# A change to a kernel

A Trainium2 kernel in raw Bass. Each change is traced through the code before it is run; then its result is given, and at the end why.

## The inputs

The reference program's inputs, by name, type and shape:

~~~text
L0_attn_x: float32 [16, 512, 128]
L0_attn_ln_g: float32 [128]
L0_attn_ln_b: float32 [128]
L0_attn_Wq: float32 [128, 128]
L0_attn_bq: float32 [128]
L0_attn_Wk: float32 [128, 128]
L0_attn_bk: float32 [128]
L0_attn_Wv: float32 [128, 128]
L0_attn_bv: float32 [128]
L0_attn_Wp: float32 [128, 128]
L0_attn_Wo: float32 [128, 128]
L0_attn_bo: float32 [128]
L0_attn_u_bias: float32 [16, 8]
L0_attn_v_bias: float32 [16, 8]
L0_ffn_k0: bool [256, 512]
L0_ffn_k1: bool [512, 512]
L0_ffn_k2: bool [512, 128]
L0_ffn_s0: float32 []
L0_ffn_s1: float32 []
L0_ffn_s2: float32 []
~~~

## The kernel

This version passes the check below.

~~~python
from contextlib import ExitStack
import concourse.bass as bass
from concourse import mybir
ALU = mybir.AluOpType
ACT = mybir.ActivationFunctionType
F32 = mybir.dt.float32
F32R = mybir.dt.float32r
U8 = mybir.dt.uint8
P = 128
EPS = 1e-5
GROUP = 4
ROWS = 32
BIAS_ROWS = (3, 7)
def attention_mlp(nc, x, consts, wp, pe_t, k0, k1, k2, out):
    B, S, D = x.shape
    H, DH = 16, 8
    assert D == P and H * DH == P and S == 512 and k0.shape[1] == S
    NT = S // P
    UNITS = B * H
    GROUPS = H // GROUP
    F1, F2 = k0.shape[1], k1.shape[1]
    C1, C2 = F1 // P, F2 // P
    SCALE = float(DH) ** -0.5
    PITCH = S + 1
    SHIFT_H = 8
    CONTENT_LAG = 6
    TURN_H = 2 * CONTENT_LAG + 5
    VALUES_H = TURN_H + 1
    N_X = 4
    N_POS = 4
    N_SC = 6
    N_SHIFT = 6
    N_PT = 4
    N_ACT = 3
    shift = nc.dram_tensor("shift", [N_SHIFT, S * PITCH], F32, kind="Internal").ap()
    with ExitStack() as ctx:
        def sb(name, shape, dt=F32):
            return ctx.enter_context(nc.sbuf_tensor(name, shape, dt))
        def psum(name, shape):
            return ctx.enter_context(nc.psum_tensor(name, shape, F32))
        def sem(name):
            return ctx.enter_context(nc.semaphore(name))
        c_sb = sb("c_sb", [P, consts.shape[1]])
        at = [0]
        def const(width):
            at[0] += width
            return c_sb[:, at[0] - width:at[0]]
        id_sb = const(P)
        cols = const(10)
        G, BB, BO, S0, S1, S2, BQ, BK, U, LOW_K = (cols[:, i:i + 1] for i in range(10))
        bv_row = const(D)
        w_sb = {n: const(D) for n in ("q", "k", "v", "o")}
        u_all = const(D).rearrange("p (h d) -> p h d", d=DH)
        v_all = const(D).rearrange("p (h d) -> p h d", d=DH)
        assert at[0] == consts.shape[1]
        bias_q = sb("bias_q", [P, 1])
        biased = sb("biased", [P, H, DH])
        by_bias = sb("by_bias", [P, H])
        col2 = sb("col2", [P, 2])
        w0 = sb("w0", [P, F1], F32R)
        w1 = sb("w1", [P, C1, F2], F32R)
        w2 = sb("w2", [P, C2, D], F32R)
        half_pow = sb("half_pow", [P, NT])
        x_sb = sb("x_sb", [P, N_X, NT, D])
        x1_sb = sb("x1_sb", [P, NT, D])
        z_sb = sb("z_sb", [P, NT, D])
        stats = sb("stats", [P, NT, 6])
        mv = sb("mv", [P, NT, 2])
        var_eps = sb("var_eps", [P, 2, NT])
        rstd = sb("rstd", [P, 2, NT])
        x1_t = sb("x1_t", [P, 2, S], F32R)
        z_t = sb("z_t", [P, S])
        z_q = sb("z_q", [P, S])
        QS = sb("q_stack", [P, GROUPS, S], F32R)
        KS = sb("k_stack", [P, GROUPS, S], F32R)
        q_hl = sb("q_hl", [P, 2, S], F32R)
        k_hl = sb("k_hl", [P, 2, S], F32R)
        PS = sb("p_stack", [P, GROUPS, S], F32R)
        v_sb = sb("v_sb", [P, 2, NT, H, DH + 1])
        pos_sb = sb("pos_sb", [P, N_POS, NT, PITCH])
        sc_sb = sb("sc_sb", [P, N_SC, NT, S])
        nmax = sb("nmax", [P, N_SC, NT])
        pt_sb = sb("pt_sb", [P, N_PT, S])
        o_sb = sb("o_sb", [P, 2, GROUP, P])
        r_sum = sb("r_sum", [P, GROUP, NT])
        heads = sb("heads", [P, NT, H, DH])
        pe_sb = heads[:, :, :, :].rearrange("p t h d -> p (t h d)")
        stage = pt_sb[:, :, :].rearrange("p a c -> p (a c)").bitcast(U8)
        k0_u8 = stage[:, 0:2 * F1].rearrange("p (a n) -> p a n", a=2)
        k1_u8 = stage[:, 2 * F1:2 * F1 + C1 * F2].rearrange("p (a n) -> p a n", a=C1)
        k2_u8 = stage[:, 2 * F1 + C1 * F2:2 * F1 + C1 * F2 + C2 * D].rearrange("p (a n) -> p a n", a=C2)
        act_sb = sb("act_sb", [P, N_ACT, S])
        h1 = sb("h1", [P, C1, 2, S], F32R)
        h2 = sb("h2", [P, C2, 2, S], F32R)
        o_t = z_sb[:, :, :].rearrange("p t d -> p (t d)")
        wp_sb = sc_sb[:, 3, 0, :]
        y_t = sb("y_t", [P, S])
        ps_pos = psum("ps_pos", [P, 2, S])
        ps_con = psum("ps_con", [P, 2, S])
        ps_pt = psum("ps_pt", [P, 2, S])
        ps_av = psum("ps_av", [P, 4, P])
        ps_job = psum("ps_job", [P, S])
        s_c = sem("s_c")
        s_w = sem("s_w")
        s_wb = sem("s_wb")
        s_ones = sem("s_ones")
        s_bias = sem("s_bias")
        s_wf = sem("s_wf")
        s_x = [sem(f"s_x{i}") for i in range(N_X)]
        s_chain = sem("s_chain")
        s_pool = sem("s_pool")
        s_bn = sem("s_bn")
        s_st = sem("s_st")
        s_rstd = sem("s_rstd")
        s_zt = sem("s_zt")
        s_x1, s_z = sem("s_x1n"), sem("s_z")
        s_job = sem("s_job")
        s_jev = sem("s_jev")
        s_hl = sem("s_hl")
        s_fill = sem("s_fill")
        s_qh, s_kh = sem("s_qh"), sem("s_kh")
        s_q = [sem(f"s_q{g}") for g in range(GROUPS)]
        s_k = [sem(f"s_k{g}") for g in range(GROUPS)]
        s_ps = sem("s_ps")
        s_pos, s_con = sem("s_pos"), sem("s_con")
        s_pe = sem("s_pe")
        s_out_w = [sem(f"s_pout{i}") for i in range(N_POS)]
        s_in = [sem(f"s_in{i}") for i in range(N_SC)]
        s_ttr = sem("s_ttr")
        s_sub = sem("s_sub")
        s_pt = sem("s_pt")
        s_exp = sem("s_exp")
        s_av = sem("s_av")
        s_oev = sem("s_oev")
        s_out = sem("s_out")
        ONES = 4
        def wait(eng, s, n):
            if n > 0:
                eng.wait_ge(s, n)
        ORDER = []
        AT = {}
        def add(half, name, b, c=0, many=1):
            AT.setdefault(half, []).append((name, b, c, 0, many))
            for i in range(1, many):
                AT.setdefault(half + i, []).append((name, b, c, i, many))
        EARLY = ((-32, "TZ", 0), (-31, "PG", 0), (-30, "QB", 0), (0, "KB", 0), (1, "PG", 1), (1, "T1", 0),
                 (3, "L0", 0), (4, "PG", 2), (4, "L0", 1), (5, "V", 0), (6, "L0", 2), (7, "PG", 3), (8, "L0", 3))
        FRONT = ((-19, "T1", 0), (-18, "TZ", 0), (-11, "QB", 0), (-9, "V", 0), (-5, "L0", 0), (-3, "L0", 1),
                 (-1, "KB", 0), (0, "L0", 2), (8, "L0", 3))
        MIDDLE = ((9, "L1", 0, 2), (15, "L1", 1, 2), (17, "L1", 2, 2), (24, "L1", 3, 2), (33, "L2", 0, 2),
                  (39, "TO", 0), (44, "TO", 1))
        BACK = ((52, "TO", 2), (54, "TO", 3), (58, "TH", 0), (60, "WO", 0), (62, "TY", 0))
        END = ((46, "TO", 2), (51, "TO", 3), (52, "TH", 0), (53, "WO", 0), (54, "TY", 0))
        for b in range(B):
            for half, name, c, *many in (FRONT if b else EARLY) + MIDDLE + (BACK if b < B - 1 else END):
                add(32 * b + half, name, b, c, *many)
        STATS, NORM_X, NORM_Z = -50, -41, -28
        HALVES = range(-32, 2 * UNITS + 32)
        STEPS = range(-16, UNITS + 16)
        for h in HALVES:
            ORDER += [j[:3] for j in AT.get(h, []) if j[3] == j[4] - 1]
        JOB = {j: i + 1 for i, j in enumerate(ORDER)}
        def parts(h):
            return AT.get(h, [])
        def taken(h):
            return [j[:3] for j in AT.get(h, []) if j[3] == j[4] - 1]
        def job(name, b, c=0):
            return JOB[(name, b, c)] if b >= 0 else 0
        BANK = {("TZ", 0, 0): ps_pt[:, 0, :], ("QB", 0, 0): ps_pt[:, 1, :], ("PG", 0, 0): ps_con[:, 0, :],
                ("PG", 0, 1): ps_con[:, 1, :], ("PG", 0, 2): ps_con[:, 0, :], ("PG", 0, 3): ps_con[:, 1, :]}
        RAW = {("QB", 0, 0): sc_sb[:, 4, 0, :], ("PG", 0, 0): sc_sb[:, 5, 0, :], ("PG", 0, 1): sc_sb[:, 5, 1, :],
               ("PG", 0, 2): sc_sb[:, 5, 2, :], ("PG", 0, 3): sc_sb[:, 5, 3, :]}
        SPLITS = ("T1", "L0", "L1", "QB", "KB")
        ACTS = {}
        for j in ORDER:
            if j[0] in SPLITS and j not in RAW:
                ACTS[j] = len(ACTS)
        def batch_at(h, half):
            b, rest = divmod(h - half, 32)
            return b if rest == 0 and 2 <= b < B else None
        def unit(n, lag):
            return n - lag if 0 <= n - lag < UNITS else None
        def half_of(h, lag):
            k = h - lag
            return divmod(k, 2) if 0 <= k < 2 * UNITS else (None, None)
        def blocks(h, lag):
            u, i = divmod(h - lag, 2)
            return [(v, t) for v, t in ((u - 1, i + 2), (u, i)) if 0 <= v < UNITS]
        def content_end(u):
            return 2 * u + 3 + 2 * CONTENT_LAG
        def score_halves(h):
            return min(max(h + 1, 0), 2 * UNITS + 2)
        def scored(h, lag):
            k = h - lag
            return 0 if k < 0 else min(k + 1, 2) + 2 * max(min(k, 2 * UNITS - 1) - 1, 0) \
                + min(max(k - 2 * UNITS + 1, 0), 2)
        def scale_rows(eng, b, k):
            src, dst = x_sb[:, b % N_X], (x1_sb, z_sb)[k]
            for t in range(NT):
                last = eng.tensor_scalar(dst[:, t, :], src[:, t, :], mv[:, t, 0:1], rstd[:, k, t:t + 1],
                                         ALU.subtract, ALU.mult)
            last.then_inc((s_x1, s_z)[k], 1)
        def chunks(flat):
            return flat.rearrange("(a q c) -> q a c", a=4, q=P // 4)
        block = ctx.enter_context(nc.Block())
        @block.sync
        def _(sp):
            def load_x(b):
                wait(sp, s_out, 16 * (b - N_X + 1))
                sp.dma_start(x_sb[:, b % N_X].rearrange("p t d -> p (t d)"), chunks(x[b].rearrange("s d -> (s d)"))) \
                  .then_inc(s_x[b % N_X], 16)
            load_x(0)
            for dst, src in ((k0_u8, k0), (k1_u8, k1), (k2_u8, k2)):
                sp.dma_start(dst, src.rearrange("(a p) n -> p a n", p=P)).then_inc(s_wb, 16)
            load_x(1)
            for n in STEPS:
                it, slot = n // 16, n % 16
                if it >= 2 and slot == 1:
                    sp.wait_ge(s_jev, job("TY", it - 2))
                    sp.dma_start(chunks(out[it - 2].rearrange("s d -> (s d)")),
                                 x_sb[:, (it - 2) % N_X].rearrange("p t d -> p (t d)")).then_inc(s_out, 16)
                if 0 <= it and it + 2 < B and slot == 4:
                    load_x(it + 2)
                u = unit(n, 1)
                if u is not None:
                    sp.wait_ge(s_pe, score_halves(2 * u + 3))
                    if u >= N_SHIFT:
                        v = u - N_SHIFT
                        sp.wait_ge(s_in[v % N_SC], 16 * (v // N_SC + 1))
                    sp.dma_start(chunks(shift[u % N_SHIFT]),
                                 pos_sb[:, u % N_POS].rearrange("p t c -> p (t c)")) \
                      .then_inc(s_out_w[u % N_POS], 16)
            sp.wait_ge(s_jev, job("TY", B - 1))
            sp.dma_start(chunks(out[B - 1].rearrange("s d -> (s d)")),
                         x_sb[:, (B - 1) % N_X].rearrange("p t d -> p (t d)")).then_inc(s_out, 16)
            sp.wait_ge(s_out, 16 * B)
        @block.gpsimd
        def _(pool):
            done = [0]
            def own(ins):
                done[0] += 1
                ins.then_inc(s_pool, 1)
                pool.wait_ge(s_pool, done[0])
            pool.memset(half_pow[:, :], -0.5).then_inc(s_ones, 1)
            pool.memset(pos_sb[:, :, :, 0:1], 0.0).then_inc(s_ones, 1)
            pool.memset(v_sb[:, :, :, :, DH:DH + 1], 1.0).then_inc(s_ones, 1)
            pool.memset(QS[:, :, :].bitcast(F32), 1.0).then_inc(s_fill, 1)
            pool.memset(KS[:, :, :].bitcast(F32), 0.0).then_inc(s_fill, 1)
            def scales(b):
                pool.wait_ge(s_st, b + 1)
                own(pool.tensor_scalar(var_eps[:, 1, :], mv[:, :, 1], 1.0 + EPS, EPS * EPS, ALU.mult, ALU.add))
                own(pool.tensor_tensor(rstd[:, 1, :], var_eps[:, 1, :], half_pow[:, :], ALU.pow))
                if b < 2:
                    pool.sem_inc(s_rstd, 1)
                own(pool.tensor_scalar(var_eps[:, 0, :], mv[:, :, 1], EPS, None, ALU.add))
                own(pool.tensor_tensor(rstd[:, 0, :], var_eps[:, 0, :], half_pow[:, :], ALU.pow))
                if b < 2:
                    pool.sem_inc(s_rstd, 1)
            def norm(b, k):
                wait(pool, s_job, job(("T1", "TZ")[k], b - 1))
                if k == 1:
                    wait(pool, s_job, job("WO", b - 3))
                scale_rows(pool, b, k)
            def split(name, b, c):
                k = ACTS[(name, b, c)]
                src = act_sb[:, k % N_ACT, :]
                pool.wait_ge(s_jev, job(name, b, c))
                if name in ("QB", "KB"):
                    dst, ready, landed = {"QB": (q_hl, s_qh, s_q), "KB": (k_hl, s_kh, s_k)}[name]
                    wait(pool, landed[GROUPS - 1], 48 * b)
                    own(pool.tensor_copy(dst[:, 0, :], src))
                    pool.tensor_tensor(dst[:, 1, :], src, dst[:, 0, :].bitcast(F32), ALU.subtract).then_inc(s_hl, 1)
                    pool.wait_ge(s_hl, k + 1)
                    pool.sem_inc(ready, 1)
                else:
                    dst, read = {"T1": (x1_t[:, :, :], job("L0", b - 1, C1 - 1)),
                                 "L0": (h1[:, c], job("L1", b - 1, C2 - 1)),
                                 "L1": (h2[:, c], job("L2", b - 1))}[name]
                    wait(pool, s_job, read)
                    own(pool.tensor_copy(dst[:, 0, :], src))
                    pool.tensor_tensor(dst[:, 1, :], src, dst[:, 0, :].bitcast(F32), ALU.subtract) \
                        .then_inc(s_hl, 1)
            def spread(k, stack, hl, thirds, ready, landed):
                b, g = divmod(k, GROUPS)
                if not 0 <= b < B:
                    return
                pool.wait_ge(ready, b + 1)
                if b > 0:
                    pool.wait_ge(s_con, scored(content_end(H * (b - 1) + GROUP * (g + 1) - 1), 2 * CONTENT_LAG))
                for third, part in enumerate(thirds):
                    pool.dma_start(stack[third:P:4, g, :], hl[32 * g:32 * g + 32, part, :]).then_inc(landed[g], 16)
            scales(0)
            pool.wait_ge(s_c, 16)
            for h in HALVES:
                for name, b, c in taken(h):
                    if (name, b, c) in ACTS:
                        split(name, b, c)
                if h % 8 == 0:
                    if h == -8:
                        pool.wait_ge(s_fill, 2)
                    spread(h // 8 + 1, QS, q_hl, (0, 0, 1), s_qh, s_q)
                if h % 8 == 2:
                    spread(h // 8, KS, k_hl, (0, 1, 0), s_kh, s_k)
                if h == 5:
                    scales(1)
                b = batch_at(h, NORM_X)
                if b is not None:
                    scales(b)
                    norm(b, 0)
                b = batch_at(h, NORM_Z)
                if b is not None:
                    norm(b, 1)
        @block.scalar
        def _(act):
            act.wait_ge(s_ones, ONES)
            act.activation(nmax[:, 0, :], half_pow[:, 0:NT], ACT.Identity, bias=0.0, scale=1.0)
            act.dma_start(c_sb[:, :], consts).then_inc(s_c, 16)
            act.dma_start(wp_sb, wp).then_inc(s_w, 16)
            act.dma_start(pe_sb[:, :], pe_t).then_inc(s_w, 16)
            act.wait_ge(s_c, 16)
            def take_job(name, b, c):
                k = job(name, b, c)
                if name in ("V", "TO", "WO", "TY"):
                    return
                act.wait_ge(s_job, k)
                if (name, b, c) == ("TZ", 0, 0):
                    act.activation(z_q[:, :], BANK[(name, b, c)], ACT.Identity, bias=BB, scale=G).then_inc(s_jev, 1)
                    return
                if (name, b, c) in RAW:
                    if name == "PG":
                        act.copy(RAW[(name, b, c)], BANK[(name, b, c)]).then_inc(s_jev, 1)
                        return
                    act.wait_ge(s_bias, 2)
                    act.activation(RAW[(name, b, c)], BANK[(name, b, c)], ACT.Identity, bias=bias_q[:, 0:1],
                                   scale=1.0).then_inc(s_jev, 1)
                    act.activation(z_t[:, :].rearrange("d (a q t) -> d t q a", a=4, t=NT),
                                   BANK[("TZ", 0, 0)].rearrange("d (t q a) -> d t q a", a=4, t=NT),
                                   ACT.Identity, bias=BB, scale=G).then_inc(s_zt, 1)
                    return
                if name in SPLITS:
                    wait(act, s_hl, ACTS[(name, b, c)] - N_ACT + 1)
                    dst = act_sb[:, ACTS[(name, b, c)] % N_ACT, :]
                if name == "T1":
                    last = act.copy(dst, ps_job[:, :])
                elif name == "TH":
                    last = act.copy(o_t, ps_job[:, :])
                elif name == "TZ":
                    last = act.activation(z_q[:, :], ps_job[:, :], ACT.Identity, bias=BB, scale=G)
                elif name in ("QB", "KB"):
                    bias = (bias_q[:, 0:1], BK)[name == "KB"]
                    last = act.activation(dst, ps_job[:, :], ACT.Identity, bias=bias, scale=1.0)
                elif name in ("L0", "L1"):
                    if b == 0:
                        act.wait_ge(s_bias, 3)
                    k = ("L0", "L1").index(name)
                    last = act.activation(dst, ps_job[:, :], ACT.Relu, scale=col2[:, k:k + 1])
                else:
                    wait(act, s_job, job("TY", b - 1))
                    last = act.activation(y_t[:, :], ps_job[:, :], ACT.Identity, bias=BO, scale=S2)
                last.then_inc(s_jev, 1)
            for h in HALVES:
                u, i = half_of(h, SHIFT_H)
                if i == 0:
                    act.wait_ge(s_out_w[u % N_POS], 16 * (u // N_POS + 1))
                    wait(act, s_pt, 2 * (u - N_SC + 1))
                    act.dma_start(sc_sb[:, u % N_SC].rearrange("p t c -> p (t c)"),
                                  chunks(shift[u % N_SHIFT, S:S + S * S])) \
                       .then_inc(s_in[u % N_SC], 16)
                todo = sorted(blocks(h, 0), key=lambda v: v[0] % N_POS)
                if todo:
                    act.wait_ge(s_pos, score_halves(h))
                    for u, t in todo:
                        if t == 0 and u >= N_POS:
                            act.wait_ge(s_out_w[u % N_POS], 16 * (u // N_POS))
                    to = [pos_sb[:, u % N_POS, t, 1:PITCH] for u, t in todo]
                    if len(to) == 2:
                        to = bass.AP(tensor=to[0].tensor, offset=to[0].offset,
                                     ap=[to[0].ap[0], [to[1].offset - to[0].offset, 2], [1, S]])
                        act.copy(to, ps_pos[:, :, :]).then_inc(s_pe, 1)
                    else:
                        act.copy(to[0], ps_pos[:, 0, :]).then_inc(s_pe, 1)
                u, i = half_of(h, TURN_H)
                if u is not None:
                    k = 2 * u + i
                    act.wait_ge(s_pt, k + 1)
                    if k == 0:
                        act.wait_ge(s_wf, 3)
                    wait(act, s_av, k - 1)
                    act.activation(pt_sb[:, 2 * i:2 * i + 2, :], ps_pt[:, :, :], ACT.Exp, scale=-1.0) \
                       .then_inc(s_exp, 1)
                for j in taken(h):
                    take_job(*j)
                for name, b, c in taken(h - 1):
                    if name == "TZ" and b > 0:
                        act.wait_ge(s_jev, job("TZ", b))
                        act.copy(z_t[:, :].rearrange("d (a q t) -> d t q a", a=4, t=NT),
                                 z_q[:, :].rearrange("d (t q a) -> d t q a", a=4, t=NT)).then_inc(s_zt, 1)
        @block.vector
        def _(dve):
            done = [0]
            def own(ins):
                done[0] += 1
                ins.then_inc(s_chain, 1)
                dve.wait_ge(s_chain, done[0])
            dve.memset(ps_av[:, :, :], 0.0).then_inc(s_ones, 1)
            def norm_stats(b, part):
                src = x_sb[:, b % N_X]
                if part == 0:
                    dve.wait_ge(s_x[b % N_X], 16 * (b // N_X + 1))
                    wait(dve, s_x1, b)
                    wait(dve, s_z, b)
                for t in range(2 * part, 2 * part + 2) if part < 2 else ():
                    dve.bn_stats(stats[:, t, :], src[:, t, :]).then_inc(s_bn, 1)
                if part == 2:
                    dve.wait_ge(s_bn, NT * (b + 1))
                    for t in range(NT):
                        last = dve.bn_aggr(mv[:, t, :], stats[:, t, :])
                    last.then_inc(s_st, 1)
            def stack(dst, src, low, ready):
                own(dve.tensor_tensor(dst, src, low.broadcast_to([P, S]), ALU.mult))
                dve.tensor_tensor(dst, src, dst.bitcast(F32), ALU.subtract).then_inc(ready, 1)
            def take_job(name, b, c):
                if name not in ("V", "TO", "WO", "TY"):
                    return
                dve.wait_ge(s_job, job(name, b, c))
                if name == "V":
                    wait(dve, s_av, 2 * H * (b - 1))
                    last = dve.tensor_tensor(
                        v_sb[:, b % 2, :, :, 0:DH],
                        ps_job[:, :].rearrange("p (j h d) -> p j h d", j=NT, d=DH),
                        bv_row.rearrange("p (h d) -> p h d", d=DH).unsqueeze(1)
                        .broadcast_to([P, NT, H, DH]), ALU.add)
                elif name == "TO":
                    four = ps_job[:, :].rearrange("p (h t r) -> p h t r", h=GROUP, t=NT)
                    own(dve.reciprocal(r_sum[:, :, :], four[:, :, :, DH]))
                    last = dve.tensor_tensor(heads[:, :, GROUP * c:GROUP * (c + 1), :].rearrange("p t h d -> p h t d"),
                                             four[:, :, :, 0:DH],
                                             r_sum[:, :, :].unsqueeze(3).broadcast_to([P, GROUP, NT, DH]), ALU.mult)
                elif name == "WO":
                    last = dve.tensor_tensor(y_t[:, :], ps_job[:, :], y_t[:, :], ALU.add)
                else:
                    x_out = x_sb[:, b % N_X].rearrange("p t c -> p (t c)")
                    last = dve.tensor_tensor(x_out, ps_job[:, :], x_out, ALU.add)
                last.then_inc(s_jev, 1)
            for k in range(3):
                norm_stats(0, k)
            dve.wait_ge(s_rstd, 1)
            scale_rows(dve, 0, 1)
            dve.wait_ge(s_c, 16)
            dve.wait_ge(s_w, 32)
            def heads_first(w):
                return w.rearrange("p (h r) -> p h r", r=32)
            w = heads_first(wp_sb)
            own(dve.tensor_tensor(v_all, v_all, u_all, ALU.subtract))
            own(dve.tensor_tensor(biased[:, :, :], w[:, :, 0:4 * DH:4], v_all, ALU.mult))
            own(dve.reduce_sum(by_bias[:, :], biased[:, :, :], axis=mybir.AxisListType.X))
            for r in BIAS_ROWS:
                last = dve.tensor_copy(w[:, :, r], by_bias[:, :])
            last.then_inc(s_bias, 1)
            dve.tensor_tensor(bias_q[:, :], BQ, U, ALU.add).then_inc(s_bias, 1)
            dve.tensor_scalar(col2[:, 0:2], cols[:, 3:5], 2.0, None, ALU.mult).then_inc(s_bias, 1)
            dve.wait_ge(s_wb, 48)
            half0 = y_t[:, :]
            dve.tensor_scalar(w0[:, :], k0_u8[:, 0, :], 2.0, None, ALU.mult)
            own(dve.tensor_scalar(half0, k0_u8[:, 1, :], 2.0, None, ALU.mult))
            dve.tensor_tensor(w0[:, :], w0[:, :].bitcast(F32), half0, ALU.subtract).then_inc(s_wf, 1)
            dve.wait_ge(s_jev, job("PG", 0, 0))
            stack(PS[:, 0, :], RAW[("PG", 0, 0)], LOW_K, s_ps)
            dve.wait_ge(s_jev, job("QB", 0))
            own(dve.tensor_copy(q_hl[:, 0, :], RAW[("QB", 0, 0)]))
            dve.tensor_tensor(q_hl[:, 1, :], RAW[("QB", 0, 0)], q_hl[:, 0, :].bitcast(F32), ALU.subtract) \
               .then_inc(s_qh, 1)
            dve.wait_ge(s_rstd, 2)
            scale_rows(dve, 0, 0)
            for h in HALVES:
                for name, b, c in taken(h):
                    if name == "PG" and c > 0:
                        dve.wait_ge(s_jev, job("PG", 0, c))
                        stack(PS[:, c, :], RAW[("PG", 0, c)], LOW_K, s_ps)
                if 2 <= h < 5:
                    norm_stats(1, h - 2)
                if h == 5:
                    dve.tensor_scalar(w1[:, :, :], k1_u8, 2.0, -1.0, ALU.mult, ALU.add).then_inc(s_wf, 1)
                    dve.tensor_scalar(w2[:, :, :], k2_u8, 2.0, -1.0, ALU.mult, ALU.add).then_inc(s_wf, 1)
                if h == 9:
                    dve.wait_ge(s_rstd, 4)
                    dve.wait_ge(s_job, job("T1", 0))
                    scale_rows(dve, 1, 0)
                    scale_rows(dve, 1, 1)
                o, i = half_of(h - 1, VALUES_H)
                if i == 1 and o % 4 == 3:
                    dve.wait_ge(s_av, 2 * (o + 1))
                    k = o // GROUP
                    if k >= 2:
                        dve.wait_ge(s_job, job("TO", (k - 2) // GROUPS, (k - 2) % GROUPS))
                    dve.tensor_copy(o_sb[:, k % 2, :, :], ps_av[:, :, :]).then_inc(s_oev, 1)
                todo = blocks(h, 2 * CONTENT_LAG)
                before = scored(h - 1, 2 * CONTENT_LAG)
                for k, (m, t) in enumerate(todo):
                    if t == 0:
                        dve.wait_ge(s_in[m % N_SC], 16 * (m // N_SC + 1))
                    dve.wait_ge(s_con, before + k + 1)
                    dve.tensor_tensor_reduce(sc_sb[:, m % N_SC, t, :], ps_con[:, k, :],
                                             sc_sb[:, m % N_SC, t, :], -SCALE, 3.4e38, ALU.add, ALU.min,
                                             nmax[:, m % N_SC, t:t + 1]).then_inc(s_ttr, 1)
                if not todo:
                    for j in taken(h):
                        take_job(*j)
                for k, (m, t) in enumerate(todo):
                    dve.wait_ge(s_ttr, before + k + 1)
                    dve.tensor_scalar(sc_sb[:, m % N_SC, t, :], sc_sb[:, m % N_SC, t, :],
                                      nmax[:, m % N_SC, t:t + 1], None, ALU.subtract).then_inc(s_sub, 1)
                    if k == 0:
                        for j in taken(h):
                            take_job(*j)
                for k in range(3):
                    b = batch_at(h, STATS + k)
                    if b is not None:
                        norm_stats(b, k)
        @block.tensor
        def _(pe):
            pe.wait_ge(s_c, 16)
            pe.wait_ge(s_ones, ONES)
            def job_parts(name, b, c):
                out = BANK.get((name, b, c), ps_job[:, :])
                if name == "QB":
                    return [lambda: pe.matmul(out, w_sb["q"], z_q[:, :], start=True, stop=True)]
                if name in ("KB", "V"):
                    pe.wait_ge(s_zt, b + 1)
                if name == "KB":
                    return [lambda: pe.matmul(out, w_sb["k"], z_t[:, :], start=True, stop=True)]
                if name == "PG":
                    return [lambda: pe.matmul(out, wp_sb[:, c * P:(c + 1) * P], pe_sb[:, :],
                                              start=True, stop=True)]
                if name == "WO":
                    return [lambda: pe.matmul(ps_job[:, :], w_sb["o"], o_t, start=True, stop=True)]
                if name in ("T1", "TZ", "V", "TO", "TH", "TY"):
                    def block(t):
                        dst, cut = out[:, t * P:(t + 1) * P], slice(t * P, (t + 1) * P)
                        if name == "V":
                            return pe.matmul(dst, z_t[:, cut], w_sb["v"], start=True, stop=True)
                        if name == "TO":
                            if t == 0:
                                pe.wait_ge(s_oev, GROUPS * b + c + 1)
                            return pe.transpose(dst, o_sb[:, (GROUPS * b + c) % 2, t, :], id_sb)
                        if name == "TH":
                            return pe.transpose(dst, heads[:, t, :, :].rearrange("p h d -> p (h d)"), id_sb)
                        if name == "TY":
                            return pe.transpose(dst, y_t[:, cut], id_sb)
                        src, ready = ((x1_sb, s_x1), (z_sb, s_z))[name == "TZ"]
                        if t == 0:
                            pe.wait_ge(ready, b + 1)
                        return pe.transpose(dst, src[:, t, :], id_sb)
                    return [lambda t=t: block(t) for t in range(NT)]
                w, src, before = {"L0": (w0, x1_t[:, :, :].unsqueeze(1), [("T1", b, 0)]),
                                  "L1": (w1, h1, [("L0", b, a) for a in range(C1)]),
                                  "L2": (w2, h2, [("L1", b, a) for a in range(C2)])}[name]
                def product(a, hl):
                    if b == 0 and c == 0 and a == 0 and hl == 0:
                        pe.wait_ge(s_wf, {"L0": 1, "L1": 2, "L2": 3}[name])
                    if hl == 0:
                        pe.wait_ge(s_hl, ACTS[before[a]] + 1)
                    lhs = w[:, c * P:(c + 1) * P] if name == "L0" else w[:, a, c * P:(c + 1) * P]
                    return pe.matmul(ps_job[:, :], lhs, src[:, a, hl, :],
                                     start=(a == 0 and hl == 0), stop=(a == len(before) - 1 and hl == 1))
                return [lambda a=a, hl=hl: product(a, hl) for a in range(len(before)) for hl in range(2)]
            banked = [0]
            def do_job(name, b, c, part, many):
                k, todo = job(name, b, c), job_parts(name, b, c)
                first, end = (-(-len(todo) * i // many) for i in (part, part + 1))
                if part == 0 and (name, b, c) not in BANK:
                    wait(pe, s_jev, banked[0])
                    banked[0] = k
                if part == 0 and (name, b, c) in BANK:
                    if name == "PG" and c == 0:
                        pe.wait_ge(s_w, 32)
                    if name == "PG":
                        pe.wait_ge(s_bias, 1)
                        if c >= 2:
                            pe.wait_ge(s_jev, job("PG", 0, c - 2))
                    if name == "QB":
                        pe.wait_ge(s_jev, job("TZ", 0))
                for i in range(first, end):
                    last = todo[i]()
                if end == len(todo):
                    last.then_inc(s_job, 1)
            def at(u):
                h = u % H
                base = 32 * (h % GROUP)
                return slice(base, base + ROWS), h // GROUP
            def positions(u, t, bank, last):
                b, (rows, g) = u // H, at(u)
                if t == 0 and u % GROUP == 0:
                    pe.wait_ge(s_q[g], 48 * (b + 1))
                    pe.wait_ge(s_ps, g + 1 if b == 0 else GROUPS)
                ins = pe.matmul(ps_pos[:, bank, :], QS[rows, g, t * P:(t + 1) * P], PS[rows, g, :],
                                start=True, stop=True)
                if last:
                    ins.then_inc(s_pos, 1)
            def content(u, t, bank, before):
                b, (rows, g) = u // H, at(u)
                if t == 0 and u % GROUP == 0:
                    pe.wait_ge(s_k[g], 48 * (b + 1))
                wait(pe, s_ttr, before)
                pe.matmul(ps_con[:, bank, :], QS[rows, g, t * P:(t + 1) * P], KS[rows, g, :],
                          start=True, stop=True).then_inc(s_con, 1)
            def turn(u, i):
                if i == 0:
                    pe.wait_ge(s_sub, scored(content_end(u) - 1, 2 * CONTENT_LAG) + 1)
                wait(pe, s_exp, 2 * u + i)
                for j in (2 * i, 2 * i + 1):
                    for t in range(NT):
                        last = pe.transpose(ps_pt[:, j % 2, t * P:(t + 1) * P],
                                            sc_sb[:, u % N_SC, t, j * P:(j + 1) * P], id_sb)
                last.then_inc(s_pt, 1)
            def values(u, i):
                b, h = u // H, u % H
                if i == 0:
                    if h == 0:
                        pe.wait_ge(s_jev, job("V", b))
                    if h % 4 == 0:
                        wait(pe, s_oev, u // 4)
                pe.wait_ge(s_exp, 2 * u + i + 1)
                for j in (2 * i, 2 * i + 1):
                    for t in range(NT):
                        last = pe.matmul(ps_av[32 * t:32 * t + DH + 1, h % 4, :], v_sb[:, b % 2, j, h, :],
                                         pt_sb[:, j, t * P:(t + 1) * P], start=(j == 0), stop=(j == NT - 1))
                last.then_inc(s_av, 1)
            for half in HALVES:
                pos, con = blocks(half, 0), blocks(half, 2 * CONTENT_LAG)
                bank = {v: k for k, v in enumerate(sorted(pos, key=lambda v: v[0] % N_POS))}
                if pos:
                    wait(pe, s_pe, score_halves(half - 1))
                for k in range(2):
                    if k < len(pos):
                        positions(*pos[k], bank[pos[k]], k == len(pos) - 1)
                    if k < len(con):
                        first = k == 0 and len(blocks(half - 1, 2 * CONTENT_LAG)) == 2
                        content(*con[k], k, scored(half - 1, 2 * CONTENT_LAG) - first)
                u, i = half_of(half, TURN_H)
                if u is not None:
                    turn(u, i)
                for j in parts(half):
                    do_job(*j)
                u, i = half_of(half, VALUES_H)
                if u is not None:
                    values(u, i)
def kernel(**inputs):
    import numpy as np
    import concourse.bacc as bacc
    from concourse.bass_utils import run_bass_kernel_spmd
    D, S, H, DH = 128, 512, 16, 8
    GR = H // GROUP
    def spread(a):
        a = np.asarray(a)
        lead = a.shape[:-1]
        o = np.zeros((*lead, H, 32), a.dtype)
        for piece in range(3):
            o[..., piece::4] = a.reshape(*lead, H, DH)
        return o.reshape(*lead, H * 32)
    pos = np.arange(S, dtype=np.float32)[:, None]
    div = np.exp(np.arange(0, D, 2, dtype=np.float32) * np.float32(-np.log(10000.0) / D)).astype(np.float32)
    ang = (pos * div).astype(np.float32)
    pe = np.stack([np.sin(ang), np.cos(ang)], axis=-1).reshape(S, D).astype(np.float32)
    g = {k[3:]: np.asarray(v) for k, v in inputs.items()}
    def every(a):
        return np.broadcast_to(np.asarray(a).reshape(1, -1), (D, np.asarray(a).size))
    row = np.arange(D) % 32
    low_k = ((row % 4 == 1) | (row == BIAS_ROWS[1])).astype(np.float32).reshape(D, 1)
    vectors = [g["attn_ln_g"], g["attn_ln_b"], g["attn_bo"], every(g["ffn_s0"])[:, 0], every(g["ffn_s1"])[:, 0],
               every(g["ffn_s2"])[:, 0], g["attn_bq"], g["attn_bk"], g["attn_u_bias"]]
    consts = np.concatenate(
        [np.eye(D, dtype=np.float32)] + [v.reshape(D, 1) for v in vectors] + [low_k]
        + [every(g["attn_bv"]), g["attn_Wq"], g["attn_Wk"], g["attn_Wv"], g["attn_Wo"],
           every(g["attn_u_bias"]), every(g["attn_v_bias"])], axis=1)
    data = {
        "x": g["attn_x"], "consts": consts,
        "wp": spread(g["attn_Wp"]), "pe_t": np.ascontiguousarray(pe.T),
        "k0": g["ffn_k0"], "k1": g["ffn_k1"], "k2": g["ffn_k2"],
    }
    nc = bacc.Bacc("TRN2", target_bir_lowering=False, num_devices=1)
    arrays, args = {}, []
    for name, a in data.items():
        a = np.ascontiguousarray(a)
        arrays[f"in_{name}"] = a
        args.append(nc.dram_tensor(f"in_{name}", a.shape, mybir.dt.from_np(a.dtype), kind="ExternalInput").ap())
    out = nc.dram_tensor("out", g["attn_x"].shape, F32, kind="ExternalOutput").ap()
    attention_mlp(nc, *args, out)
    r = run_bass_kernel_spmd(nc, [arrays], core_ids=[0])
    return r.results[0]["out"]
~~~

## The check

Each version is built for the chip and then run in the instruction-level simulator with its race detector on. The run must end, and the outputs must be finite and agree with the reference within bounds. A version can fail by a data race, a semaphore race, a deadlock, NaN or inf, wrong values, a read of memory that it has not written, or a refusal by the build. The simulator fills memory that was never written with NaN and refuses most reads of bytes that still belong to an earlier tile.

## Change 1, to the kernel above

~~~diff
--- before.py
+++ after.py
@@ -124,7 +124,7 @@
         s_ps = sem("s_ps")
         s_pos, s_con = sem("s_pos"), sem("s_con")
         s_pe = sem("s_pe")
-        s_out_w = [sem(f"s_pout{i}") for i in range(N_POS)]
+        s_out_w = [[sem(f"s_pout{i}_{k}") for k in range(2)] for i in range(N_POS)]
         s_in = [sem(f"s_in{i}") for i in range(N_SC)]
         s_ttr = sem("s_ttr")
         s_sub = sem("s_sub")
@@ -209,30 +209,28 @@
                 wait(sp, s_out, 16 * (b - N_X + 1))
                 sp.dma_start(x_sb[:, b % N_X].rearrange("p t d -> p (t d)"), chunks(x[b].rearrange("s d -> (s d)"))) \
                   .then_inc(s_x[b % N_X], 16)
+            def write(u, k):
+                if not 0 <= u < UNITS:
+                    return
+                if u >= N_SHIFT:
+                    v = u - N_SHIFT
+                    sp.wait_ge(s_in[v % N_SC], 16 * (v // N_SC + 1))
+                part = slice(2 * k * PITCH, 2 * (k + 1) * PITCH)
+                sp.dma_start(chunks(shift[u % N_SHIFT])[:, :, part],
+                             pos_sb[:, u % N_POS, 2 * k:2 * k + 2].rearrange("p t c -> p (t c)")) \
+                  .then_inc(s_out_w[u % N_POS][k], 16)
             load_x(0)
             for dst, src in ((k0_u8, k0), (k1_u8, k1), (k2_u8, k2)):
                 sp.dma_start(dst, src.rearrange("(a p) n -> p a n", p=P)).then_inc(s_wb, 16)
             load_x(1)
             for n in STEPS:
                 it, slot = n // 16, n % 16
-                if it >= 2 and slot == 1:
-                    sp.wait_ge(s_jev, job("TY", it - 2))
-                    sp.dma_start(chunks(out[it - 2].rearrange("s d -> (s d)")),
-                                 x_sb[:, (it - 2) % N_X].rearrange("p t d -> p (t d)")).then_inc(s_out, 16)
                 if 0 <= it and it + 2 < B and slot == 4:
                     load_x(it + 2)
-                u = unit(n, 1)
-                if u is not None:
-                    sp.wait_ge(s_pe, score_halves(2 * u + 3))
-                    if u >= N_SHIFT:
-                        v = u - N_SHIFT
-                        sp.wait_ge(s_in[v % N_SC], 16 * (v // N_SC + 1))
-                    sp.dma_start(chunks(shift[u % N_SHIFT]),
-                                 pos_sb[:, u % N_POS].rearrange("p t c -> p (t c)")) \
-                      .then_inc(s_out_w[u % N_POS], 16)
-            sp.wait_ge(s_jev, job("TY", B - 1))
-            sp.dma_start(chunks(out[B - 1].rearrange("s d -> (s d)")),
-                         x_sb[:, (B - 1) % N_X].rearrange("p t d -> p (t d)")).then_inc(s_out, 16)
+                if 0 <= n <= UNITS:
+                    sp.wait_ge(s_pe, score_halves(2 * n + 1))
+                    write(n - 1, 1)
+                    write(n, 0)
             sp.wait_ge(s_out, 16 * B)
         @block.gpsimd
         def _(pool):
@@ -289,6 +287,10 @@
                     pool.wait_ge(s_con, scored(content_end(H * (b - 1) + GROUP * (g + 1) - 1), 2 * CONTENT_LAG))
                 for third, part in enumerate(thirds):
                     pool.dma_start(stack[third:P:4, g, :], hl[32 * g:32 * g + 32, part, :]).then_inc(landed[g], 16)
+            def store(b):
+                pool.wait_ge(s_jev, job("TY", b))
+                pool.dma_start(chunks(out[b].rearrange("s d -> (s d)")),
+                               x_sb[:, b % N_X].rearrange("p t d -> p (t d)")).then_inc(s_out, 16)
             scales(0)
             pool.wait_ge(s_c, 16)
             for h in HALVES:
@@ -299,6 +301,8 @@
                     if h == -8:
                         pool.wait_ge(s_fill, 2)
                     spread(h // 8 + 1, QS, q_hl, (0, 0, 1), s_qh, s_q)
+                if h % 32 == 2 and 2 <= h // 32 <= B:
+                    store(h // 32 - 2)
                 if h % 8 == 2:
                     spread(h // 8, KS, k_hl, (0, 1, 0), s_kh, s_k)
                 if h == 5:
@@ -310,6 +314,7 @@
                 b = batch_at(h, NORM_Z)
                 if b is not None:
                     norm(b, 1)
+            store(B - 1)
         @block.scalar
         def _(act):
             act.wait_ge(s_ones, ONES)
@@ -361,7 +366,8 @@
             for h in HALVES:
                 u, i = half_of(h, SHIFT_H)
                 if i == 0:
-                    act.wait_ge(s_out_w[u % N_POS], 16 * (u // N_POS + 1))
+                    act.wait_ge(s_out_w[u % N_POS][0], 16 * (u // N_POS + 1))
+                    act.wait_ge(s_out_w[u % N_POS][1], 16 * (u // N_POS + 1))
                     wait(act, s_pt, 2 * (u - N_SC + 1))
                     act.dma_start(sc_sb[:, u % N_SC].rearrange("p t c -> p (t c)"),
                                   chunks(shift[u % N_SHIFT, S:S + S * S])) \
@@ -370,8 +376,8 @@
                 if todo:
                     act.wait_ge(s_pos, score_halves(h))
                     for u, t in todo:
-                        if t == 0 and u >= N_POS:
-                            act.wait_ge(s_out_w[u % N_POS], 16 * (u // N_POS))
+                        if t % 2 == 0 and u >= N_POS:
+                            act.wait_ge(s_out_w[u % N_POS][t // 2], 16 * (u // N_POS))
                     to = [pos_sb[:, u % N_POS, t, 1:PITCH] for u, t in todo]
                     if len(to) == 2:
                         to = bass.AP(tensor=to[0].tensor, offset=to[0].offset,
~~~

### Trace

1. The diff, hunk by hunk.
 - `s_out_w` becomes 4 × 2 semaphores, indexed by pos slot and by half of the blocks.
 - SP: `write(u, k)` stores blocks 2k and 2k+1 of `pos_sb[:, u % 4]` into `shift[u % 6]`. The out DMAs leave SP. The step loop calls `write(n - 1, 1)` and `write(n, 0)` after one `s_pe` wait.
 - Pool: `store(b)` waits `s_jev` and sends `x_sb[:, b % 4]` to `out[b]`. It is called at `h % 32 == 2`, and once more after the loop.
 - ACT: the shift load waits on both halves' semaphores. The pos copy waits at `t % 2 == 0` on `[t // 2]`.

2. Semaphore count. The four added ones bring the total to about 57, far below the 256 per NeuronCore. No buffer grows, so no space sum is needed.

3. Shapes of `write`. `chunks(shift[...])` is [32, 4, 2052], since 512·513/128 = 2052 = 4·513. For k=0 the slice is 0:1026, and for k=1 it is 1026:2052. The source is [128, 2·513 = 1026], contiguous in each partition. 32·4·1026 = 128·1026, and the free order (t, c) is that of the old full-width copy, so k=1 begins at t=2. The two halves are disjoint and together cover all 2052 columns. An SBUF source and a DRAM destination on SP are an ordinary plain DMA.

4. Are the blocks written before `write` reads them? `s_pe` rises once per half h with `blocks(h, 0)` nonempty. Half 2n copies (n-1, 2) and (n, 0); half 2n+1 copies (n-1, 3) and (n, 1). SP waits `score_halves(2 * n + 1)` = 2n+2, so halves 0..2n+1 are done.
 - n=0: value 2, blocks (0,0) and (0,1) are done; `write(-1, 1)` returns.
 - n=7: value 16, halves 14 and 15 have given (6,2), (7,0), (6,3), (7,1), just what `write(6, 1)` and `write(7, 0)` read.
 - n=UNITS: value 2·UNITS+2, the cap and the true total; (UNITS-1, 2..3) are done and `write(UNITS, 0)` returns. `STEPS` reaches UNITS+15, so this trip runs.

 Column 0 comes from Pool's memset. ACT waits `s_ones` 4 before any copy, and SP inherits that through `s_pe`.

5. Can ACT overwrite a slot that a DMA still reads? The copy of (u, 0) at half 2u waits `[0]` for 16·(u//4), the first half of u-4. The copy of (u, 2) at half 2u+2 waits `[1]` for the same count. Blocks 1 and 3 follow their partners on ACT. Moreover the load of u-4 sits at half 2(u-4)+8 = 2u, at the head of the ACT loop, and waits both halves to 16·((u-4)//4+1) = 16·(u//4). While `write(n, 0)` reads blocks 0 and 1, ACT writes blocks 2 and 3, from column 2·513+1 on: disjoint bytes.

6. Could a later increment meet an `s_out_w` wait? The next increment of `[u % 4][0]` is `write(u+4, 0)`, which needs `s_pe` 2u+10, hence ACT's half 2u+9. The load wait is at half 2u+8, earlier on the same engine. For `[1]`, `write(u+4, 1)` needs 2u+12. Each semaphore has one DMA in flight at a time, as the Trainium skill's page on DMA asks when it warns of two DMAs sharing a count.

7. The shift slot. Both halves of u wait `s_in[(u-6) % 6]` for 16·((u-6)//6+1). The next increment there is the load of u itself, which waits for both writes of u. The load reads S..S+S·S, bytes from both halves, and waits both. Nothing is read unwritten.

8. Does the earlier `write(n, 0)` deadlock? It needs load n-6, issued by ACT at half 2n-4, before the half 2n+1 that SP has already seen. Load u at half 2u+8 needs `write(u, 1)` at SP step u+1, whose `s_pe` is 2u+4, from half 2u+3. The cycle does not form.

9. `store` against `TY`. For b < B-1, TY is at half 32b+62, and the store at 32(b+2)+2, four halves later. For the loop's last, h//32 = B gives `store(B - 2)` at 32B+2, inside `HALVES`. `store(B - 1)` follows the loop, with TY at 32(B-1)+54. Each batch is stored once, totalling 16·B, SP's last wait. `s_jev` is shared by ACT and DVE, but PE waits `banked[0]` before each next job on `ps_job`, so its order is that of the jobs.

10. Does SP's `load_x` hang on Pool? At step 16·it+4 it waits `s_out` for 16·(it-1), stores 0..it-2; the last of them is at Pool half 32·it+2. SP's block there holds back `write(16·it+3, 1)`, so ACT can stall only at half 32·it+14. Pool's earlier needs lie below that: spread at h=32·it waits content through half 32·it-3, TY is at 32·it-2, and the L0 split is at 32·it. `store` comes before that half's spread. Pool therefore arrives and SP is released.

11. Can `store(it-1)` add to `s_out` while SP still waits for store it-2, now that another engine issues it? DMA completions on one queue are not FIFO, per the Trainium skill's page on DMA, so queue order does not help. But store it-1 needs TY at half 32·it+30, and ACT cannot pass half 32·it+14 until SP leaves the wait and issues `write(16·it+3, 1)`. That chain (SP wait, shift write, `s_out_w`, ACT load, scores, TY, `s_jev`) orders the increment after the wait. Once loads end, only the full 16·B is awaited, and no subset reaches it.

12. Removed SP waits on `s_jev`. They guarded the out DMA, now guarded on Pool. The overwrite by `load_x` still follows TY through `s_out`. Pool's DMA touches SBUF and DRAM only, with no transpose, so it is legal there.

13. Weighing. The riskiest new access is the early `write(n, 0)` beside ACT copies into the same slot; `sp.wait_ge(s_pe, score_halves(2 * n + 1))` and the disjoint blocks close it. The shared `s_out`, now raised from Pool, is closed by the chain of step 11. No fault stands, and a pass is forecast.

Verdict before the run: it passes the check (chance of passing: 90 in 100).

### Result

The version passed the check. It also gave the right result on a Trainium2 chip.

## Why change 1 passed

A near version failed with a semaphore race:

~~~text
SemaphoreRace: SP (I-1353) increments semaphore 156:s_out from 240 to 256 and is not ordered after Pool (I-28785)'s wait for it >= 240, which can be met by Pool (I-3253) (incremented it to 240) and also by this update: on hardware the wait may pass after either.
~~~

From that version to this one:

~~~diff
--- before.py
+++ after.py
@@ -232,7 +232,4 @@
                     write(n - 1, 1)
                     write(n, 0)
-            sp.wait_ge(s_jev, job("TY", B - 1))
-            sp.dma_start(chunks(out[B - 1].rearrange("s d -> (s d)")),
-                         x_sb[:, (B - 1) % N_X].rearrange("p t d -> p (t d)")).then_inc(s_out, 16)
             sp.wait_ge(s_out, 16 * B)
         @block.gpsimd
@@ -291,4 +288,8 @@
                 for third, part in enumerate(thirds):
                     pool.dma_start(stack[third:P:4, g, :], hl[32 * g:32 * g + 32, part, :]).then_inc(landed[g], 16)
+            def store(b):
+                pool.wait_ge(s_jev, job("TY", b))
+                pool.dma_start(chunks(out[b].rearrange("s d -> (s d)")),
+                               x_sb[:, b % N_X].rearrange("p t d -> p (t d)")).then_inc(s_out, 16)
             scales(0)
             pool.wait_ge(s_c, 16)
@@ -302,8 +303,5 @@
                     spread(h // 8 + 1, QS, q_hl, (0, 0, 1), s_qh, s_q)
                 if h % 32 == 2 and 2 <= h // 32 <= B:
-                    b = h // 32 - 2
-                    pool.wait_ge(s_jev, job("TY", b))
-                    pool.dma_start(chunks(out[b].rearrange("s d -> (s d)")),
-                                   x_sb[:, b % N_X].rearrange("p t d -> p (t d)")).then_inc(s_out, 16)
+                    store(h // 32 - 2)
                 if h % 8 == 2:
                     spread(h // 8, KS, k_hl, (0, 1, 0), s_kh, s_k)
@@ -317,4 +315,5 @@
                 if b is not None:
                     norm(b, 1)
+            store(B - 1)
         @block.scalar
         def _(act):
~~~

The easiest place to break was `s_out`, the one count that every output store raises. Here all stores go through `store(b)` on Pool, with `store(B - 1)` after its loop, so one engine issues every increment.

The near version left the last store on SP: `sp.wait_ge(s_jev, job("TY", B - 1))` and a `sp.dma_start` ending in `.then_inc(s_out, 16)`. With 256 as the full count, B is 16. Pool's fifteen stores end at 240, and SP's takes the count from 240 to 256. The message says that Pool's wait for 240 can be met by Pool's own update or by SP's, which nothing orders after the wait. Nor is SP's update ordered after the increments that the wait counted, which would also have removed this race. That is the deciding rule, and the message reports its breach. The skill page on DMA warns likewise that a later DMA's increments can fill a shared count before an earlier one has landed.

No printed Pool line waits on `s_out`. The wait is likely a closing one added for Pool's own DMAs. With the last store on Pool it would ask for all 256, which no subset of the stores can meet.

Inside the loop, `load_x` waits on SP for `16 * (b - N_X + 1)`. Store it-1 cannot be issued before that wait is left, because its TY depends on shift writes that SP issues later. No chip run of the near version is shown.

The trace in hindsight. Steps 9 and 11 decided it: all stores are Pool's, each once, totalling 16·B, and SP's load wait precedes the next store. Step 11's "only the full 16·B is awaited" matches the printed waits, but the near version's message shows a Pool wait that has no printed line, so the trace did not name the exact risk that the single issuer removes. The result settles for this run the split `s_out_w` counts of steps 5 and 6 and the deadlock doubts of steps 8 and 10.

To carry over. When DMA stores that share one completion semaphore move to another engine, check that no store is left on the old engine whose increment could meet a wait, even one not printed, meant for the new engine's stores.
